# A change to a kernel

A Trainium2 kernel in raw Bass. Each change is traced through the code before it is run; then its result is given, and at the end why.

## The inputs

From the reference program:

~~~python
kernel_name = 'mk_decoder_preln_d2_seqx_r4_e7abf7'
~~~

The reference program's inputs, by name, type and shape:

~~~text
x: float32 [4, 512, 512]
ctx_1024: float32 [4, 512, 256]
L0_attn_in_proj_w: float32 [2048, 512]
L0_attn_conv_w: float32 [1024, 4]
L0_attn_conv_b: float32 [1024]
L0_attn_x_proj_w: float32 [160, 1024]
L0_attn_dt_ln_w: float32 [128]
L0_attn_B_ln_w: float32 [16]
L0_attn_C_ln_w: float32 [16]
L0_attn_dt_proj_w: float32 [1024, 128]
L0_attn_dt_bias: float32 [1024]
L0_attn_A_log: float32 [1024, 16]
L0_attn_D_skip: float32 [1024]
L0_attn_out_proj_w: float32 [512, 1024]
L0_xattn_Wq: float32 [512, 2048]
L0_xattn_Wk: float32 [256, 2048]
L0_xattn_Wv: float32 [256, 2048]
L0_xattn_Wo: float32 [2048, 512]
L0_xattn_gq: float32 [128]
L0_xattn_gk: float32 [128]
L0_ffn_gate_w: float32 [8, 512]
L0_ffn_W: float32 [512, 512]
L0_ffn_atoms: float32 [64, 4096]
L0_ffn_expert_atom_weights: float32 [8, 64]
L0_ffn_importance: float32 [8, 4096]
L0_ffn_mask_idx: int32 [4096]
L1_attn_Wq: float32 [512, 512]
L1_attn_Wk: float32 [512, 512]
L1_attn_Wv: float32 [512, 512]
L1_attn_Wo: float32 [512, 512]
L1_xattn_Wq: float32 [512, 512]
L1_xattn_bq: float32 [512]
L1_xattn_Wk: float32 [256, 512]
L1_xattn_bk: float32 [512]
L1_xattn_Wv: float32 [256, 512]
L1_xattn_bv: float32 [512]
L1_xattn_Wkv_dca: float32 [256, 1024]
L1_xattn_bkv_dca: float32 [1024]
L1_xattn_qn_w: float32 [32]
L1_xattn_qn_b: float32 [32]
L1_xattn_kn_w: float32 [32]
L1_xattn_kn_b: float32 [32]
L1_xattn_kn_dca_w: float32 [32]
L1_xattn_kn_dca_b: float32 [32]
L1_xattn_Wo: float32 [512, 512]
L1_xattn_bo: float32 [512]
L1_ffn_gate_w: float32 [12, 512]
L1_ffn_w1: float32 [12, 64, 512]
L1_ffn_w2: float32 [12, 512, 64]
L1_ffn_w3: float32 [12, 64, 512]
~~~

## The kernel

This version passes the check below. Parts that the changes do not touch are left out, as marked.

~~~python
import math
from contextlib import ExitStack, contextmanager
import numpy as np
import concourse.bass as bass
from concourse import mybir
F32 = mybir.dt.float32
BF16 = mybir.dt.bfloat16
I32 = mybir.dt.int32
U32 = mybir.dt.uint32
ALU = mybir.AluOpType
ACT = mybir.ActivationFunctionType
AX_X = mybir.AxisListType.X
ABSMAX = bass.bass_isa.ReduceOp.absmax
ds = bass.ds
P = 128
NB = 4
S = 512
H = 512
T = NB * S
TT = S // P
HC = H // P
# ... lines 22 to 24 left out
def section(nc, *names):
    with ExitStack() as ctx:
        sems = [ctx.enter_context(nc.semaphore(n, num=FIRST_SEM + k)) for k, n in enumerate(names)]
        with nc.Block() as block:
            yield (block, *sems)
        nc.all_engine_barrier(sems_to_clear=range(FIRST_SEM, FIRST_SEM + len(names)))
class Order:
    def __init__(self, eng, sem):
        self.eng, self.sem, self.n = eng, sem, 0
    def after(self, ins):
        ins.then_inc(self.sem, 1)
        self.n += 1
        self.eng.wait_ge(self.sem, self.n)
# ... lines 38 to 41 left out
def along(ap, n):
    return ap.unsqueeze(2).broadcast_to([ap.shape[0], ap.shape[1], n])
def rsqrt(dve, own, r, v, t):
    own.after(dve.tensor_scalar(t.bitcast(I32), v.bitcast(I32), 1, None, ALU.logical_shift_right))
    own.after(dve.tensor_scalar(r.bitcast(I32), t.bitcast(I32), -1.0, float(0x5F3759DF), ALU.mult, ALU.add))
    for _ in range(4):
        own.after(dve.tensor_tensor(t, r, r, ALU.mult))
        own.after(dve.scalar_tensor_tensor(out=t, in0=t, scalar=-0.5, in1=v, op0=ALU.mult, op1=ALU.mult))
        own.after(dve.scalar_tensor_tensor(out=r, in0=t, scalar=1.5, in1=r, op0=ALU.add, op1=ALU.mult))
# ... lines 51 to 53 left out
        def _(pool):
            pool.memset(ident[:], 0.0).then_inc(s_pool, 1)
            pool.wait_ge(s_pool, 1)
            pool.affine_select(out=ident[:], in_=ident[:], compare_op=ALU.not_equal, fill=1.0, base=0,
                               pattern=[[-1, P]], channel_multiplier=1).then_inc(s_pool, 1)
        @block.vector
        def _(dve):
            dve.wait_ge(s_pool, 2)
            dve.tensor_copy(identb[:], ident[:])
def norm_all(nc, tag, xa, xT, ident, quant=None, loads=(), rows=None, gate=None, keep=None):
# ... lines 64 to 68 left out
        xn = keep if keep is not None else ctx.enter_context(nc.sbuf_tensor(f"xn_{tag}", [P, RX, H], F32))
        st = ctx.enter_context(nc.sbuf_tensor(f"st_{tag}", [P, NT, 6], F32))
        mv = ctx.enter_context(nc.sbuf_tensor(f"mv_{tag}", [P, NT, 2], F32))
        rs = ctx.enter_context(nc.sbuf_tensor(f"rs_{tag}", [P, 3, NT], F32))
        ps = ctx.enter_context(nc.psum_tensor(f"nps_{tag}", [P, R, H], F32))
# ... lines 74 to 173 left out
        def sb(name, shape, dt, c=ctx):
            return c.enter_context(nc.sbuf_tensor(name, shape, dt))
# ... lines 176 to 190 left out
            wq = sb("wq", [P, HC, 2 * DIN], BF16, c2)
# ... lines 192 to 204 left out
    rows = CELLS // 4
    zeros = spread(zero[:], rows // P * NE0 // S)
# ... lines 207 to 215 left out
        def sb(name, shape, dt=F32):
            return ctx.enter_context(nc.sbuf_tensor(name, shape, dt))
        xn = sb("xn_m", [P, R, H])
        st = sb("st_m", [P, NT, 6])
# ... lines 220 to 240 left out
        ps = ctx.enter_context(nc.psum_tensor("nps_m", [P, R, H], F32))
# ... lines 242 to 462 left out
        ps = ctx.enter_context(nc.psum_tensor("ip_ps", [P, 2, NB * S], F32))
# ... lines 464 to 492 left out
            def _(pool):
                pool.memset(hs[:, :, :, 0:PAD], 0.0).then_inc(s_pad, 1)
                pool.wait_ge(s_mx, 1)
                pool.partition_all_reduce(mxa[:], mx[:], P, ABSMAX).then_inc(s_mxa, 1)
                add_cells(pool, rmw, s_sum, 0, CELL_STEPS[0])
# ... lines 498 to 619 left out
        def sb(name, shape, dt):
            return ctx.enter_context(nc.sbuf_tensor(name, shape, dt))
        ps = ctx.enter_context(nc.psum_tensor("xp_ps", [P, TT, 512], F32))
# ... lines 623 to 625 left out
        sq = sb("xp_sq", [P, TT, XP], F32)
# ... lines 627 to 630 left out
        parts = ((0, RK), (RK, NS), (RK + NS, NS))
# ... lines 632 to 634 left out
            def _(pool):
                add_cells(pool, rmw, s_sum, CELL_STEPS[0], CELL_STEPS[1])
            @block.sync
            def _(sp):
                for b in range(NB):
                    sp.wait_ge(s_be, b + 1)
                    sp.dma_start(bcd[:, b * S:(b + 1) * S], bct[:, b * S:(b + 1) * S]).then_inc(s_st, 16)
                sp.wait_ge(s_st, 16 * NB)
# ... lines 643 to 709 left out
KC = CC // P
# ... lines 711 to 715 left out
        def sb(name, shape, dt=F32):
            return ctx.enter_context(nc.sbuf_tensor(name, shape, dt))
# ... lines 718 to 727 left out
            def _(pool):
                add_cells(pool, rmw, s_sum, CELL_STEPS[1], CELL_STEPS[2])
                pool.wait_ge(rmw[-1], 16 * ST)
# ... lines 731 to 819 left out
def scan(nc, A, xa, u, gate, dsk, a_neg, soft, sgd, bcd, kv, ssk, ident):
    N = TILES * NCH
    dtd, dud = soft
    keys, values, _ = kv
    PIECES = 4
    with ExitStack() as ctx:
        def sb(name, shape, dt=F32):
            return ctx.enter_context(nc.sbuf_tensor(name, shape, dt))
        cT = sb("kv_cT", [P, 2, KC, S])
        wkv = sb("kv_w", [P, 2, 2, KC, 2 * XD])
        stage = sb("kv_out", [P, PIECES, S])
        sq = sb("kv_sq", [P, 2, S])
# ... lines 832 to 841 left out
        yps = ctx.enter_context(nc.psum_tensor("y_ps", [P, 2, S], F32))
        dA = ctx.enter_context(nc.psum_tensor("sc_dA", [P, 2, NG, S], F32))
# ... lines 844 to 847 left out
            def _(dve):
                dve.memset(hot[:], 0.0).then_inc(s_lift, 1)
                dve.wait_ge(s_lift, 1)
                dve.memset(hot[:, STEPS - 1:STEPS], 1.0)
                dve.memset(lift[:, 0:1], 128.0 - MAGIC)
                dve.memset(lift[:, 1:2], 255.0)
                dve.tensor_scalar(dsk[:], dsk[:], 1.0 / (S_U * S_B * S_C), None, ALU.mult)
# ... lines 855 to 887 left out
                def context(b):
                    if b >= 2:
                        sp.wait_ge(s_kmm, PIECES * CT * (b - 1))
                    sp.dma_start(cT[:, b % 2], A["ctxT"][:, b * S:(b + 1) * S].rearrange("(c p) t -> p c t",
                                                                                         p=P)).then_inc(s_c[b % 2], 16)
# ... lines 893 to 946 left out
                def squares(k, i):
                    n = (2 * (k % CT) + i) * NB + k // CT
                    pe.wait_ge(s_ksq, 2 * k + i + 1)
                    pe.matmul(skp[0:STEPS, :], hot[:, STEPS - 1 - n:2 * STEPS - 1 - n], sq[:, i, :],
                              start=(k == 0 and i == 0), stop=(k == TILES - 1 and i == 1)).then_inc(s_kss, 1)
# ... lines 952 to 1105 left out
        ps = ctx.enter_context(nc.psum_tensor("op_ps", [P, 8, H], F32))
# ... lines 1107 to 1110 left out
            def _(sp):
                for b in range(NB):
                    sp.dma_start(xa[:, b * TT:(b + 1) * TT, :], x_dram[:, b * TT:(b + 1) * TT, :]).then_inc(s_x[b], 16)
                sp.wait_ge(s_rk, 1)
                sp.dma_start(rkd, rk[:, 0, :]).then_inc(s_rkst, 16)
                for b in range(NB):
                    sp.wait_ge(s_x[b], 16)
                sp.wait_ge(s_rkst, 16)
            @block.tensor
            def _(pe):
                for t in range(NB * TT):
                    if t >= 8:
                        pe.wait_ge(s_out, t - 7)
                    for c in range(CT):
                        ins = pe.matmul(ps[:, t % 8, :], yq[:, c, t * P:(t + 1) * P], owq[:, c, :],
                                        start=(c == 0), stop=(c == CT - 1))
                    ins.then_inc(s_mm, 1)
# ... lines 1128 to 1140 left out
def cross0(nc, A, xa, ident, table, d, keys, values, rkd):
    with ExitStack() as ctx:
        def sb(name, shape, dt=F32):
            return ctx.enter_context(nc.sbuf_tensor(name, shape, dt))
        xT = sb("c0_xT", [P, HC, T])
        wq = sb("c0_wq", [P, 2, HC, XD])
        wo = sb("c0_wo", [P, 2, H])
# ... lines 1148 to 1151 left out
        sq = sb("c0_sq", [P, S])
        kT = sb("c0_kT", [P, 2, S])
# ... lines 1154 to 1161 left out
        var, nwt, rqr, rq, mx, bias, l, rl = (sm[:, i, :] for i in range(8))
# ... lines 1163 to 1165 left out
        ps = ctx.enter_context(nc.psum_tensor("c0_ps", [P, 8, S], F32))
# ... lines 1167 to 1169 left out
            def _(dve):
                dve.memset(ones[:], 1.0)
                dve.tensor_tensor(gqk[:], g2[:, 0:1], g2[:, 1:2], ALU.mult)
        with section(nc, "c0_q", "c0_qe", "c0_ssq", "c0_var", "c0_S", "c0_bias", "c0_exp", "c0_PT", "c0_PTa", "c0_PTd",
# ... lines 1174 to 1232 left out
                def squares(n):
                    pe.wait_ge(s_qe, n + 1)
                    for j in range(TT):
                        ins = pe.matmul(ps[:, QB, j:j + 1], sq[:, j * P:(j + 1) * P], ones[:], start=True, stop=True)
                    ins.then_inc(s_ssq, 1)
# ... lines 1238 to 1279 left out
                def project(n):
                    act.wait_ge(s_q, n + 1)
                    if n:
                        act.wait_ge(s_S, n)
                    act.activation(sq[:], ps[:, QB, :], ACT.Square)
                    act.activation(qT[:], ps[:, QB, :], ACT.Copy, scale=gqk[:]).then_inc(s_qe, 1)
# ... lines 1286 to 1300 left out
            def _(dve):
# ... lines 1302 to 1311 left out
                def summed(n):
# ... lines 1313 to 1322 left out
                for n in range(STEPS):
                    dve.wait_ge(s_S, n + 1)
                    own.after(dve.tensor_reduce(mx, ps[:, SB:SB + TT, :], AX_X, ALU.max))
                    dve.scalar_tensor_tensor(out=bias, in0=mx, scalar=-1.0, in1=rq, op0=ALU.mult,
                                             op1=ALU.mult).then_inc(s_bias, 1)
# ... lines 1328 to 1331 left out
                    dve.wait_ge(s_exp, n + 1)
                    if n:
                        dve.wait_ge(s_ye, TT * n)
                    own.after(dve.reciprocal(rl, l))
                    dve.wait_ge(s_PT, n * TT + 1)
                    dve.tensor_copy(pT[:, 0, :], ps[:, SB, :]).then_inc(s_PTd, 1)
                    if n + 1 < STEPS:
# ... lines 1339 to 1345 stand in the diff
    with ExitStack() as ctx:
        def sb(name, shape, dt=F32):
            return ctx.enter_context(nc.sbuf_tensor(name, shape, dt))
        s_x = [held.enter_context(nc.semaphore(f"e0_x{q}")) for q in range(XR)]
# ... lines 1350 to 1358 stand in the diff
        yt = sb("e0_yt", [P, YR, H])
        gy = sb("e0_gy", [P, GR, H])
# ... lines 1361 to 1364 left out
        it = sb("e0_it", [P, NTT, NE0])
        rw = sb("e0_rw", [P, 4, NTT])
        M = sb("e0_M", [P, NA, NE0])
        pre = sb("e0_pre", [P, NE0, NA])
        tot = sb("e0_tot", [P, NE0, NA])
        keep = sb("e0_keep", [P, NE0, NA])
# ... lines 1371 to 1381 left out
        tei = sb("e0_tei", [P, TL], I32)
        dst = sb("e0_dst", [P, 3, NA])
        dsi = sb("e0_dsi", [P, 3, NA], I32)
        row_u = sb("e0_row", [P, NA], U32)
        low = sb("e0_low", [P, NA, P], BF16)
        high = sb("e0_high", [P, NA, 2, TL], BF16)
        number = sb("e0_number", [P, TL])
        ids = sb("e0_ids", [P, TL], U32)
        cum = ctx.enter_context(nc.psum_tensor("e0_cum", [P, 2, NA * NE0], F32))
# ... lines 1391 to 1408 stand in the diff
                pool.iota(it[:], pattern=[[0, NTT], [1, NE0]], base=0, channel_multiplier=0,
# ... lines 1410 to 1430 left out
                pool.wait_ge(s_row, 1)
                for q in range(YR):
                    pool.wait_ge(s_st[q], 16 * len(range(q, TL, YR)))
                for n in range(NA):
# ... lines 1435 to 1438 left out
                    pool.indirect_dma_start(gy[:, n % GR, :], None, parts,
                                            bass.IndirectOffsetOnAxis(ap=row_u[:, a:a + 1], axis=0)
# ... lines 1441 to 1455 stand in the diff
                        pe.wait_ge(s_xe, i - 1)
                    for c in range(HC):
                        ins = pe.transpose(xps[:, i % 2, c, :], xs[:, i % XR, c * P:(c + 1) * P], ident[:])
                    ins.then_inc(s_xT, 1)
                turned(0)
                for i in range(TL):
                    if i + 1 < TL:
                        turned(i + 1)
                    pe.wait_ge(s_xe, i + 1)
                    pe.wait_ge(s_de, i + 1)
                    if i >= 2:
                        pe.wait_ge(s_ye, i - 1)
                    for c in range(HC):
# ... lines 1469 to 1478 stand in the diff
                    if i >= 2:
# ... lines 1480 to 1485 stand in the diff
                own.after(dve.tensor_scalar(lg[:].rearrange("p j e -> p (j e)"), lps[:, 0:NTT * NE0], -50.0, 50.0,
# ... lines 1487 to 1494 left out
                dve.wait_ge(s_it, 1)
                for k in range(2):
                    ins = dve.tensor_tensor(M[:, k * NTT:(k + 1) * NTT, :], it[:], along(tf[:, :, k], NE0), ALU.is_equal)
                ins.then_inc(s_M, 1)
# ... lines 1499 to 1538 left out
                def turned(i):
                    dve.wait_ge(s_xT, i + 1)
                    if i >= 2:
                        dve.wait_ge(s_y, i - 1)
                    dve.tensor_copy(xsT[:, i % 2], xps[:, i % 2]).then_inc(s_xe, 1)
                turned(0)
                for i in range(TL):
                    if i + 1 < TL:
                        turned(i + 1)
                    dve.wait_ge(s_y, i + 1)
                    if i >= YR:
                        dve.wait_ge(s_st[i % YR], 16 * (i // YR))
                    dve.tensor_copy(yt[:, i % YR, :], yps[:, i % 2, :]).then_inc(s_ye, 1)
                for n in range(NA):
# ... lines 1553 to 1555 left out
                        dve.wait_ge(s_out, n)
# ... lines 1557 to 1563 stand in the diff
        w = {n: sb(f"a1_{n}", [P, HC, H]) for n in ("wq", "wk", "wvT", "wo")}
        xT = sb("a1_xT", [P, HC, T])
        xn = sb("a1_xn", [P, NB * TT, H])
# ... lines 1567 to 1579 stand in the diff
                    for c in range(HC):
                        ins = pe.matmul(ps[:, 4 * (b % 2) + m, lo:S], lhs(c), rhs(c), start=(c == 0), stop=(c == HC - 1))
                    ins.then_inc(sig, 1)
                def grams(b):
                    for m in range(HC):
                        if b >= 2:
                            pe.wait_ge(s_ye, (b - 2) * HC + m + 1)
                        product(b, m, lambda j: xn[:, b * TT + j, m * P:(m + 1) * P],
                                lambda j: xn[:, b * TT + j, m * P:S], s_mG, m * P)
                def mirrored(b):
                    for m in range(1, HC):
                        pe.wait_ge(s_G, b * HC + m + 1)
# ... lines 1592 to 1623 left out
            def _(act):
# ... lines 1625 to 1628 left out
                def exps(b):
                    for m in range(HC):
                        act.wait_ge(s_bias, b * HC + m + 1)
                        act.activation(prob[:, b % 2, m, :], ps[:, 4 * (b % 2) + m, :], ACT.Exp, scale=HEAD1 ** -0.5,
                                       bias=sm[:, b % 2, 1, m:m + 1], accum_out=sm[:, b % 2, 2, m:m + 1]).then_inc(s_exp, 1)
# ... lines 1634 to 1641 left out
            def _(dve):
# ... lines 1643 to 1651 left out
                def maxima(b):
                    mx, bias = sm[:, b % 2, 0, :], sm[:, b % 2, 1, :]
# ... lines 1654 to 1657 left out
                def scaled(b):
# ... lines 1659 to 1663 left out
                    for m in range(HC):
                        dve.tensor_scalar(wor[:, b % 2, m, :], w["wo"][:, m, :], rl[:, m:m + 1], None, ALU.mult).then_inc(s_wr, 1)
                def added(b):
                    for m in range(HC):
                        dve.wait_ge(s_mY, b * HC + m + 1)
                        xt = xa[:, b * TT + m, :]
                        dve.tensor_tensor(xt, ps[:, 4 * (b % 2) + m, :], xt, ALU.add).then_inc(s_ye, 1)
                for b0 in range(0, NB, 2):
# ... lines 1672 to 1675 left out
                    for b in (b0, b0 + 1):
                        maxima(b)
# ... lines 1678 to 1690 stand in the diff
        wo = sb("c1_wo", [P, HC, H])
        xT = sb("c1_xT", [P, HC, T])
        kT = sb("c1_kT", [P, NB, HC, S])
# ... lines 1694 to 1780 stand in the diff
                    act.wait_ge(s_T, i * HC + g + 1)
                    src = ps[:, 4 + g, :]
                    if what == "q":
                        act.activation(xT[:, g, b * S:(b + 1) * S], src, ACT.Identity, scale=aff[:, 0:1],
                                       bias=aff[:, 1:2]).then_inc(s_te, 1)
                    else:
                        act.activation(kT[:, b, g, 0:MAIN], src[:, 0:MAIN], ACT.Identity, scale=aff[:, 2:3],
# ... lines 1788 to 1857 stand in the diff
    pr = ctx.enter_context(nc.sbuf_tensor("h1_p", [P, RING, 2, S], F32))
# ... lines 1859 to 1861 left out
    sm = ctx.enter_context(nc.sbuf_tensor("h1_sm", [P, RING, 4, 2, 2], F32))
# ... lines 1863 to 1878 left out
    with section(nc, "h1_S", "h1_bias", "h1_exp", "h1_rl", "h1_pd", "h1_T", "h1_ea", "h1_O", "h1_Oe", "h1_Y", "h1_ye",
                 "h1_own") as (block, s_S, s_bias, s_exp, s_rl, s_pd, s_T, s_ea, s_O, s_Oe, s_Y, s_ye, s_own):
        @block.tensor
        def _(pe):
            def scores(s):
                b, g, j, heads = place(s)
                if s >= 2:
                    pe.wait_ge(s_exp, s - 1)
                for i, h in enumerate(heads):
                    rows = slice(h * HD, (h + 1) * HD)
# ... lines 1889 to 1993 left out
NTT = NB * TT
XR1, YR1 = 6, 4
def experts1(nc, A, rows, parts, xa, out, ident, held):
    NA = SLOTS * NTT
    TL = 2 * NE1
    assert CAP <= ROOM
    with ExitStack() as ctx:
        def sb(name, shape, dt=F32):
            return ctx.enter_context(nc.sbuf_tensor(name, shape, dt))
        s_x = [held.enter_context(nc.semaphore(f"e1_x{q}")) for q in range(XR1)]
        s_g = [held.enter_context(nc.semaphore(f"e1_g{q}")) for q in range(GR)]
        gw = sb("e1_gw", [P, HC, NE1])
        w13 = sb("e1_w13", [P, HC, NE1, 2 * FE])
        w2 = sb("e1_w2", [FE, NE1, H])
        lps = ctx.enter_context(nc.psum_tensor("e1_lps", [P, S], F32))
# ... lines 2009 to 2030 left out
        keep = sb("e1_keep", [P, NE1, NA])
# ... lines 2032 to 2038 left out
        dst = sb("e1_dst", [P, 8, SLOTS, NTT])
# ... lines 2040 to 2044 left out
        ps = ctx.enter_context(nc.psum_tensor("e1_ps", [P, 7, S], F32))
# ... lines 2046 to 2051 left out
        with section(nc, "e1_it", "e1_cen", "e1_exs", "e1_M", "e1_cum", "e1_low", "e1_lst", "e1_ids", "e1_row", "e1_xT", "e1_xe",
# ... lines 2053 to 2166 left out
            def _(dve):
# ... lines 2168 to 2223 left out
                def turned(e):
                    dve.wait_ge(s_xT, 2 * (e + 1))
                    if e >= 2:
                        dve.wait_ge(s_h, e - 1)
                    dve.tensor_copy(xsT[:, e % 2], turned_ps(e)).then_inc(s_xe, 1)
# ... lines 2229 to 2250 left out
def program(nc, A, out):
    x_dram = A["x"].rearrange("b (j p) c -> p (b j) c", p=P)
    table = nc.dram_tensor("sparse_table", (CELLS + P, NE0), F32, kind="Internal").ap()
    rows = nc.dram_tensor("token_rows", (T, H), F32, kind="Internal").ap()
    soft = tuple(nc.dram_tensor(n, (NB * CT, P, S), F32, kind="Internal").ap() for n in ("scan_dt", "scan_dtu"))
    keys = nc.dram_tensor("cross_keys", (XH * NB, P, S), F32, kind="Internal").ap()
    values = nc.dram_tensor("cross_values", (XH * NB, P, TT, XD), F32, kind="Internal").ap()
# ... lines 2258 to 2263 stand in the diff
        identb = ctx.enter_context(nc.sbuf_tensor("identb", [P, P], BF16))
        constants(nc, ident, identb)
# ... lines 2266 to 2273 left out
        xa = ctx.enter_context(nc.sbuf_tensor("xa", [P, NB * TT, H], F32))
        with ExitStack() as c2:
            u = c2.enter_context(nc.sbuf_tensor("u", [P, CT, T], BF16))
            gate = c2.enter_context(nc.sbuf_tensor("gate", [P, CT, T], BF16))
            owq = c2.enter_context(nc.sbuf_tensor("owq", [P, CT, H], BF16))
            dtq = c2.enter_context(nc.sbuf_tensor("dtq", [P, T], BF16))
            zero = c2.enter_context(nc.sbuf_tensor("zero", [P, S], F32))
            mamba(nc, A, x_dram, xa, u, gate, owq, dtq, zero, rmw, soft, sgd, bcd, (keys, values, rkd), ident,
                  identb)
# ... lines 2283 to 2291 stand in the diff
    c = np.ascontiguousarray
    d = {"x": i["x"]}
# ... lines 2294 to 2316 left out
    def apart(x):
        x = x.reshape(x.shape[:-1] + (NH1, 2, HD))
        return x[..., 0, :].reshape(x.shape[:-3] + (H,)), x[..., 1, :].reshape(x.shape[:-3] + (H,))
# ... lines 2320 to 2325 stand in the diff
        d["c1_" + n] = i["L1_xattn_" + m]
    d["c1_aff"] = c(np.stack([np.tile(i["L1_xattn_" + n], HG) for n in ("qn_w", "qn_b", "kn_w", "kn_b", "kn_dca_w",
# ... lines 2328 to 2333 left out
def kernel(**inputs):
# ... lines 2335 to 2337 left out
    arrays, A = {}, {}
    for name, a in _laid_out(inputs).items():
        arrays[f"in_{name}_dram"] = a
        A[name] = nc.dram_tensor(f"in_{name}_dram", a.shape, mybir.dt.from_np(a.dtype), kind="ExternalInput").ap()
# ... lines 2342 to 2345 left out
~~~

## The check

Each version is built for the chip and then run in the instruction-level simulator with its race detector on. The run must end, and the outputs must be finite and agree with the reference within bounds. A version can fail by a data race, a semaphore race, a deadlock, NaN or inf, wrong values, a read of memory that it has not written, or a refusal by the build. The simulator fills memory that was never written with NaN and refuses most reads of bytes that still belong to an earlier tile.

## Change 1, to the kernel above

~~~diff
--- before.py
+++ after.py
@@ -1339,7 +1339,13 @@
                         deviations(n + 1)
                 summed(STEPS - 1)
 XR, YR, GR = 4, 3, 8
-def experts0(nc, A, d, rows, parts, xa, ident, held):
+NH1, HD, DCA = 16, 32, 16
+MAIN = S - DCA
+HG = P // HD
+LAST = MAIN - (TT - 1) * P
+HALVES = 2 * NB * TT
+EARLY = (2, 6, 8)
+def experts0(nc, A, d, rows, parts, xa, ident, held, raw_kv):
     NTT = NB * TT
     NA = 2 * NTT
     TL = 2 * T // P + NE0 - 1
@@ -1350,9 +1356,17 @@
         s_g = [held.enter_context(nc.semaphore(f"e0_g{q}")) for q in range(GR)]
         gw = sb("e0_gw", [P, HC, NE0])
         lps = ctx.enter_context(nc.psum_tensor("e0_lps", [P, S], F32))
+        wkv = sb("k1_w", [P, 4, KC, H])
+        cT = sb("k1_cT", [P, 2, KC, S])
+        cl = sb("k1_cl", [P, 2, 2, KC, P])
+        def context(b):
+            return [(cT[:, b % 2], A["ctxT"][:, b * S:(b + 1) * S].rearrange("(c p) t -> p c t", p=P)),
+                    (cl[:, b % 2], A["c1_cl"][b])]
         with ExitStack() as c2:
             xT = c2.enter_context(nc.sbuf_tensor("e0_xT", [P, HC, T], F32))
-            norm_all(nc, "e0", xa, xT, ident, rows=rows, gate=(gw, A["e0_gwT"].rearrange("(c p) e -> p c e", p=P), lps))
+            norm_all(nc, "e0", xa, xT, ident, rows=rows, gate=(gw, A["e0_gwT"].rearrange("(c p) e -> p c e", p=P), lps),
+                     loads=[(wkv[:], A["c1_wkv"])] + context(0) + context(1))
+        stage = sb("k1_out", [P, 3, H])
         de = sb("e0_de", [P, 2, HC, H])
         xs = sb("e0_xs", [P, XR, H])
         xsT = sb("e0_xsT", [P, 2, HC, P])
@@ -1391,18 +1405,36 @@
         lst = ctx.enter_context(nc.psum_tensor("e0_lst", [P, 2, TL], F32))
         xps = ctx.enter_context(nc.psum_tensor("e0_xps", [P, 2, HC, P], F32))
         yps = ctx.enter_context(nc.psum_tensor("e0_yps", [P, 2, H], F32))
-        with section(nc, "e0_it", "e0_M", "e0_cum", "e0_df", "e0_e2", "e0_rw", "e0_tei", "e0_low", "e0_lst",
+        banks = (xps[:, 0].rearrange("p c t -> p (c t)"), xps[:, 1].rearrange("p c t -> p (c t)"), yps[:, 1, :], yps[:, 0, :])
+        with section(nc, "k1_mm", "k1_ev", "k1_c0", "k1_c1", "k1_st0", "k1_st1", "k1_st2", "e0_it", "e0_M", "e0_cum", "e0_df", "e0_e2", "e0_rw", "e0_tei", "e0_low", "e0_lst",
                      "e0_ids", "e0_row", "e0_xT", "e0_xe", "e0_de", "e0_y", "e0_ye", "e0_out", "e0_own", "e0_ownp",
                      *(f"e0_st{q}" for q in range(YR))) as (
-                block, s_it, s_M, s_cum, s_df, s_e2, s_rw, s_tei, s_low, s_lst, s_ids, s_row, s_xT, s_xe, s_de, s_y,
+                block, s_kmm, s_kev, s_c0, s_c1, s_k0, s_k1, s_k2, s_it, s_M, s_cum, s_df, s_e2, s_rw, s_tei, s_low, s_lst, s_ids, s_row, s_xT, s_xe, s_de, s_y,
                 s_ye, s_out, s_own, s_ownp, *s_st):
+            s_c, s_kst = (s_c0, s_c1), (s_k0, s_k1, s_k2)
             @block.sync
             def _(sp):
+                def stored(n):
+                    sp.wait_ge(s_kev, n + 1)
+                    sp.dma_start(raw_kv[n // 2, n % 2], stage[:, n % 3, :]).then_inc(s_kst[n % 3], 16)
+                def following(b):
+                    sp.wait_ge(s_kmm, 2 * TT * (b - 1))
+                    for to, src in context(b):
+                        sp.dma_start(to, src).then_inc(s_c[b % 2], 16)
+                for n in range(EARLY[-1]):
+                    stored(n)
+                following(2)
                 for i in range(TL):
                     sp.wait_ge(s_ye, i + 1)
                     sp.dma_start(parts[i * P:(i + 1) * P, :], yt[:, i % YR, :]).then_inc(s_st[i % YR], 16)
+                for n in range(EARLY[-1], HALVES):
+                    stored(n)
+                    if n + 1 == 4 * TT:
+                        following(3)
                 for q in range(YR):
                     sp.wait_ge(s_st[q], 16 * len(range(q, TL, YR)))
+                for q in range(3):
+                    sp.wait_ge(s_kst[q], 16 * len(range(q, HALVES, 3)))
             @block.gpsimd
             def _(pool):
                 own = Order(pool, s_ownp)
@@ -1441,15 +1473,35 @@
                                             ).then_inc(s_g[n % GR], 16)
             @block.tensor
             def _(pe):
+                def product(n):
+                    i, (b, j) = n % 2, divmod(n // 2, TT)
+                    if b >= 2 and n % (2 * TT) == 0:
+                        pe.wait_ge(s_c[b % 2], 32)
+                    if n >= 4:
+                        pe.wait_ge(s_kev, n - 3)
+                    if j < TT - 1:
+                        pairs = [(cT[:, b % 2, c, j * P:(j + 1) * P], wkv[:, i, c, :]) for c in range(KC)]
+                    else:
+                        pairs = [(cl[:, b % 2, m, c, :], wkv[:, 2 * m + i, c, :]) for m in range(2) for c in range(KC)]
+                    for k, (lhs, rhs) in enumerate(pairs):
+                        ins = pe.matmul(banks[n % 4], lhs, rhs, start=(k == 0), stop=(k == len(pairs) - 1))
+                    ins.then_inc(s_kmm, 1)
+                for n in range(EARLY[0]):
+                    product(n)
                 pe.wait_ge(s_it, 1)
                 pe.wait_ge(s_M, 1)
                 pe.matmul(cum[:, 0, :], ones[:], M[:].rearrange("p a e -> p (a e)"), start=True, stop=True)
                 pe.matmul(cum[:, 1, :], tri[:], M[:].rearrange("p a e -> p (a e)"), start=True, stop=True).then_inc(s_cum, 1)
+                for n in range(EARLY[0], EARLY[1]):
+                    product(n)
                 for a in range(NA):
                     pe.wait_ge(s_low, a * 4 // NA + 1)
                     ins = pe.matmul(lst[:].rearrange("p k i -> p (k i)"), low[:, a, :],
                                     high[:, a].rearrange("p k i -> p (k i)"), start=(a == 0), stop=(a == NA - 1))
                 ins.then_inc(s_lst, 1)
+                for n in range(EARLY[1], EARLY[2]):
+                    product(n)
+                pe.wait_ge(s_kev, EARLY[2])
                 def turned(i):
                     pe.wait_ge(s_x[i % XR], 16 * (i // XR + 1))
                     if i >= 2:
@@ -1469,10 +1521,23 @@
                         ins = pe.matmul(yps[:, i % 2, :], xsT[:, i % 2, c, :], de[:, i % 2, c, :], start=(c == 0),
                                         stop=(c == HC - 1))
                     ins.then_inc(s_y, 1)
+                for n in range(EARLY[2], HALVES):
+                    if n == EARLY[2] + 2:
+                        pe.wait_ge(s_ye, TL)
+                    product(n)
             @block.scalar
             def _(act):
+                def taken(n):
+                    act.wait_ge(s_kmm, n + 1)
+                    if n >= 3:
+                        act.wait_ge(s_kst[n % 3], 16 * (n // 3))
+                    act.activation(stage[:, n % 3, :], banks[n % 4], ACT.Copy).then_inc(s_kev, 1)
+                for n in range(EARLY[0]):
+                    taken(n)
                 act.wait_ge(s_df, 1)
                 act.activation(rw[:, 1, :], rw[:, 0, :], ACT.Exp).then_inc(s_e2, 1)
+                for n in range(EARLY[0], EARLY[2]):
+                    taken(n)
                 act.wait_ge(s_tei, 1)
                 for i in range(TL):
                     e = act.value_load(tei[0:1, i:i + 1], min_val=0, max_val=NE0 - 1)
@@ -1480,6 +1545,8 @@
                         act.wait_ge(s_y, i - 1)
                     act.activation(de[:, i % 2], d[:, :, ds(e, 1), :].rearrange("p c a r -> p (c a) r"),
                                    ACT.Copy).then_inc(s_de, 1)
+                for n in range(EARLY[2], HALVES):
+                    taken(n)
             @block.vector
             def _(dve):
                 own = Order(dve, s_own)
@@ -1557,7 +1624,7 @@
                     dve.scalar_tensor_tensor(out=xa[:, j, :], in0=gy[:, n % GR, :], scalar=rw[:, 2 + k, j:j + 1],
                                              in1=xa[:, j, :], op0=ALU.mult, op1=ALU.add).then_inc(s_out, 1)
 HEAD1 = 16
-def attn1(nc, A, xa, ident):
+def attn1(nc, A, xa, ident, raw_kv, kn, vn, kst):
     with ExitStack() as ctx:
         def sb(name, shape, dt=F32):
             return ctx.enter_context(nc.sbuf_tensor(name, shape, dt))
@@ -1567,13 +1634,72 @@
         mats = sb("a1_mats", [P, 2, 2, HC, H])
         wor = sb("a1_wor", [P, 2, HC, H])
         sm = sb("a1_sm", [P, 2, 4, HC])
-        norm_all(nc, "a1", xa, xT, ident, keep=xn, loads=[
-            (w[n][:], A[f"a1_{n}"].rearrange("(c p) n -> p c n", p=P)) for n in ("wq", "wk", "wvT", "wo")])
+        bk = sb("k1_bk", [P, 2, H])
+        bv = sb("k1_bv", [P, 2, H])
+        loads = [(w[n][:], A[f"a1_{n}"].rearrange("(c p) n -> p c n", p=P)) for n in ("wq", "wk", "wvT", "wo")]
+        for dst, main, second in ((bk, "c1_bk", "c1_bkd"), (bv, "c1_bv", "c1_bvd")):
+            loads += [(dst[:, 0, :], A[main].partition_broadcast(P)),
+                      (dst[0:LAST, 1, :], A[main].partition_broadcast(LAST)),
+                      (dst[LAST:P, 1, :], A[second].partition_broadcast(DCA))]
+        norm_all(nc, "a1", xa, xT, ident, keep=xn, loads=loads)
+        kb = sb("k1_kb", [P, 3, H])
+        vb = sb("k1_vb", [P, 3, H])
+        ksq = sb("k1_sq", [P, H])
+        mean = sb("k1_mean", [P, NH1])
         ps = ctx.enter_context(nc.psum_tensor("a1_ps", [P, 8, S], F32))
         gram, keyed, prob, zed, vo = (mats[:, :, i] for i in (0, 1, 0, 1, 0))
-        with section(nc, "a1_mG", "a1_G", "a1_tr", "a1_low", "a1_mU", "a1_U", "a1_mS", "a1_bias", "a1_exp", "a1_wr", "a1_mZ",
+        with section(nc, "k1_kd", "k1_vd", "k1_ss", "k1_own", *(f"k1_kl{q}" for q in range(3)), *(f"k1_vl{q}" for q in range(3)),
+                     *(f"k1_ks{q}" for q in range(3)), *(f"k1_vs{q}" for q in range(3)), "a1_mG", "a1_G", "a1_tr", "a1_low", "a1_mU", "a1_U", "a1_mS", "a1_bias", "a1_exp", "a1_wr", "a1_mZ",
                      "a1_Z", "a1_mV", "a1_V", "a1_mY", "a1_ye", "a1_own") as (
-                block, s_mG, s_G, s_tr, s_low, s_mU, s_U, s_mS, s_bias, s_exp, s_wr, s_mZ, s_Z, s_mV, s_V, s_mY, s_ye, s_own):
+                block, s_kd, s_vd, s_ss, s_kown, *sems):
+            s_kl, s_vl, s_ks, s_vs = (sems[3 * i:3 * i + 3] for i in range(4))
+            s_mG, s_G, s_tr, s_low, s_mU, s_U, s_mS, s_bias, s_exp, s_wr, s_mZ, s_Z, s_mV, s_V, s_mY, s_ye, s_own = sems[12:]
+            @block.sync
+            def _(sp):
+                def load(t):
+                    q = t % 3
+                    if t >= 3:
+                        sp.wait_ge(s_ks[q], 16 * (t // 3))
+                        sp.wait_ge(s_vs[q], 16 * (t // 3))
+                    sp.dma_start(kb[:, q, :], raw_kv[t, 0]).then_inc(s_kl[q], 16)
+                    sp.dma_start(vb[:, q, :], raw_kv[t, 1]).then_inc(s_vl[q], 16)
+                for t in range(2):
+                    load(t)
+                for t in range(NB * TT):
+                    if t + 2 < NB * TT:
+                        load(t + 2)
+                    q = t % 3
+                    sp.wait_ge(s_vd, t + 1)
+                    sp.dma_start(vn[t], vb[:, q, :]).then_inc(s_vs[q], 16)
+                    sp.wait_ge(s_kd, t + 1)
+                    sp.dma_start(kn[t], kb[:, q, :]).then_inc(s_ks[q], 16)
+                for q in range(3):
+                    sp.wait_ge(s_ks[q], 16 * len(range(q, NB * TT, 3)))
+                    sp.wait_ge(s_vs[q], 16 * len(range(q, NB * TT, 3)))
+            @block.gpsimd
+            def _(pool):
+                own = Order(pool, s_kown)
+                parts = ksq[:].rearrange("p (h d) -> p h d", d=HD)
+                def summed(x, to):
+                    n = HD // 2
+                    while n:
+                        out = parts[:, :, 0:n] if n > 1 else to
+                        own.after(pool.tensor_tensor(out, x[:, :, 0:n], x[:, :, n:2 * n], ALU.add))
+                        x, n = parts, n // 2
+                for t in range(NB * TT):
+                    q, part = t % 3, t % TT // (TT - 1)
+                    heads = kb[:, q, :].rearrange("p (h d) -> p h d", d=HD)
+                    pool.wait_ge(s_vl[q], 16 * (t // 3 + 1))
+                    pool.tensor_tensor(vb[:, q, :], vb[:, q, :], bv[:, part, :], ALU.add).then_inc(s_vd, 1)
+                    pool.wait_ge(s_kl[q], 16 * (t // 3 + 1))
+                    own.after(pool.tensor_tensor(kb[:, q, :], kb[:, q, :], bk[:, part, :], ALU.add))
+                    summed(heads, mean[:].unsqueeze(2))
+                    own.after(pool.tensor_scalar(mean[:], mean[:], 1.0 / HD, None, ALU.mult))
+                    pool.tensor_tensor(heads, heads, along(mean[:], HD), ALU.subtract).then_inc(s_kd, 1)
+                    pool.wait_ge(s_kd, t + 1)
+                    own.after(pool.tensor_tensor(ksq[:], kb[:, q, :], kb[:, q, :], ALU.mult))
+                    summed(parts, kst[:, 0, t * NH1:(t + 1) * NH1].unsqueeze(2))
+                pool.sem_inc(s_ss, 1)
             @block.tensor
             def _(pe):
                 def product(b, m, lhs, rhs, sig, lo=0):
@@ -1678,13 +1804,13 @@
                         scaled(b)
                     for b in (b0, b0 + 1):
                         copies(b, vo, s_mV, s_V)
+                    if b0 + 2 == NB:
+                        dve.wait_ge(s_ss, 1)
+                        own.after(dve.tensor_scalar(kst[:, 0, :], kst[:, 0, :], 1.0 / HD, 1e-6, ALU.mult, ALU.add))
+                        rsqrt(dve, own, kst[:, 1, :], kst[:, 0, :], kst[:, 2, :])
                     for b in (b0, b0 + 1):
                         added(b)
-NH1, HD, DCA = 16, 32, 16
-MAIN = S - DCA
-HG = P // HD
-LAST = MAIN - (TT - 1) * P
-def cross1(nc, A, xa, ident):
+def cross1(nc, A, xa, ident, kn, vn, kst):
     with ExitStack() as ctx:
         def sb(name, shape, dt=F32, c=ctx):
             return c.enter_context(nc.sbuf_tensor(name, shape, dt))
@@ -1694,87 +1820,75 @@
         v = sb("c1_v", [P, NB, TT, H])
         with ExitStack() as c2:
             wq = sb("c1_wq", [P, HC, H], c=c2)
-            wkv = sb("c1_wkv", [P, 4, KC, H], c=c2)
             bq = sb("c1_bq", [P, H], c=c2)
             bo = sb("c1_bo", [P, H], c=c2)
-            bk = sb("c1_bk", [P, 2, H], c=c2)
-            bv = sb("c1_bv", [P, 2, H], c=c2)
             aff = sb("c1_aff", [P, 6], c=c2)
-            cT = sb("c1_cT", [P, KC, T], c=c2)
-            cl = sb("c1_cl", [P, NB, 2, KC, P], c=c2)
-            loads = [(cT[:], A["ctxT"].rearrange("(c p) t -> p c t", p=P)),
-                     (wq[:], A["c1_wq"].rearrange("(c p) n -> p c n", p=P)),
-                     (wo[:], A["c1_wo"].rearrange("(c p) n -> p c n", p=P)),
-                     (wkv[:], A["c1_wkv"]), (aff[:], A["c1_aff"]),
-                     (bq[:], A["c1_bq"].partition_broadcast(P)), (bo[:], A["c1_bo"].partition_broadcast(P))]
-            for dst, main, second in ((bk, "c1_bk", "c1_bkd"), (bv, "c1_bv", "c1_bvd")):
-                loads += [(dst[:, 0, :], A[main].partition_broadcast(P)),
-                          (dst[0:LAST, 1, :], A[main].partition_broadcast(LAST)),
-                          (dst[LAST:P, 1, :], A[second].partition_broadcast(DCA))]
-            norm_all(nc, "c1", xa, xT, ident, loads=loads)
-            qkv1(nc, wq, wkv, bq, bo, bk, bv, aff, xT, cT, cl, kT, v, xa, ident, c2)
+            kr = sb("c1_kr", [P, 2, TT, H], c=c2)
+            norm_all(nc, "c1", xa, xT, ident, loads=[
+                (wq[:], A["c1_wq"].rearrange("(c p) n -> p c n", p=P)),
+                (bq[:], A["c1_bq"].partition_broadcast(P)),
+                (kr[:, 0], kn[0:TT].rearrange("t p n -> p t n")),
+                (kr[:, 1], kn[TT:2 * TT].rearrange("t p n -> p t n")),
+                (bo[:], A["c1_bo"].partition_broadcast(P)), (aff[:], A["c1_aff"])])
+            qkv1(nc, A, wq, bq, bo, wo, aff, xT, kr, kn, vn, kst, kT, v, xa, ident, c2)
         with ExitStack() as c2:
             heads1(nc, xT, kT, v, wo, xa, ident, c2)
-def qkv1(nc, wq, wkv, bq, bo, bk, bv, aff, xT, cT, cl, kT, v, xa, ident, ctx):
+def qkv1(nc, A, wq, bq, bo, wo, aff, xT, kr, kn, vn, kst, kT, v, xa, ident, ctx):
     ps = ctx.enter_context(nc.psum_tensor("q1_ps", [P, 8, S], F32))
-    raw_q = ctx.enter_context(nc.sbuf_tensor("q1_raw", [P, TT, H], F32))
-    raws = (v[:, NB - 1], raw_q[:])
+    qr = ctx.enter_context(nc.sbuf_tensor("q1_raw", [P, 2, TT, H], F32))
+    sq = ctx.enter_context(nc.sbuf_tensor("q1_sqr", [P, TT, H], F32))
     st = ctx.enter_context(nc.sbuf_tensor("q1_st", [P, 3, TT * NH1], F32))
     mw = ctx.enter_context(nc.sbuf_tensor("q1_mw", [P, HC * NH1], F32))
-    UNITS = [(what, b) for b in range(NB) for what in ("k", "q", "v")]
-    TURNS = [(what, b) for b in range(NB) for what in ("k", "q")]
-    def squared(i):
-        return wq[:] if i == len(TURNS) - 1 else kT[:, NB - 1]
-    with section(nc, "q1_wk", "q1_wq", "q1_cl", "q1_mm", "q1_ev", "q1_sq", "q1_nrm", "q1_T", "q1_te", "q1_own") as (
-            block, s_wk, s_wq, s_cl, s_mm, s_ev, s_sq, s_nrm, s_T, s_te, s_own):
+    TURNS = [("k", 0), ("k", 1), ("q", 0), ("k", 2), ("q", 1), ("k", 3), ("q", 2), ("q", 3)]
+    with section(nc, "q1_wq", "q1_mm", "q1_ev", "q1_sq", "q1_nrm", "q1_kn", "q1_T", "q1_te", "q1_own", "q1_v", "q1_kl0",
+                 "q1_kl1") as (block, s_wq, s_mm, s_ev, s_sq, s_nrm, s_kn, s_T, s_te, s_own, s_v, s_kl0, s_kl1):
+        s_kl = (s_kl0, s_kl1)
+        @block.sync
+        def _(sp):
+            sp.dma_start(wo[:], A["c1_wo"].rearrange("(c p) n -> p c n", p=P)).then_inc(s_v, 16)
+            for b in range(2, NB):
+                sp.wait_ge(s_T, (TURNS.index(("k", b - 2)) + 1) * HC)
+                sp.dma_start(kr[:, b % 2], kn[b * TT:(b + 1) * TT].rearrange("t p n -> p t n")).then_inc(s_kl[b % 2], 16)
+            sp.dma_start(v[:].rearrange("p b j n -> p (b j) n"), vn.rearrange("t p n -> p t n")).then_inc(s_v, 16)
+            sp.wait_ge(s_v, 32)
         @block.tensor
         def _(pe):
-            def project(what, b):
-                n = UNITS.index((what, b))
-                if n == 0:
-                    pe.wait_ge(s_wk, 1)
-                    pe.wait_ge(s_cl, 1)
-                if n == 1:
+            def project(b):
+                if b == 0:
                     pe.wait_ge(s_wq, 1)
-                i = 0 if what == "k" else 1
                 for j in range(TT):
                     t = b * S + j * P
-                    if what == "q":
-                        pairs = [(xT[:, c, t:t + P], wq[:, c, :]) for c in range(HC)]
-                    elif j < TT - 1:
-                        pairs = [(cT[:, c, t:t + P], wkv[:, i, c, :]) for c in range(KC)]
-                    else:
-                        pairs = [(cl[:, b, m, c, :], wkv[:, 2 * m + i, c, :]) for m in range(2) for c in range(KC)]
-                    if n:
-                        pe.wait_ge(s_ev, (n - 1) * TT + j + 1)
-                    for k, (lhs, rhs) in enumerate(pairs):
-                        ins = pe.matmul(ps[:, j, :], lhs, rhs, start=(k == 0), stop=(k == len(pairs) - 1))
+                    if b:
+                        pe.wait_ge(s_ev, (b - 1) * TT + j + 1)
+                    for c in range(HC):
+                        ins = pe.matmul(ps[:, j, :], xT[:, c, t:t + P], wq[:, c, :], start=(c == 0), stop=(c == HC - 1))
                     ins.then_inc(s_mm, 1)
             def turned(what, b):
                 i = TURNS.index((what, b))
-                pe.wait_ge(s_nrm, i + 1)
+                src = (kr if what == "k" else qr)[:, b % 2]
+                pe.wait_ge(s_kn if what == "k" else s_nrm, b + 1)
                 for g in range(HC):
                     if i:
                         pe.wait_ge(s_te, (i - 1) * HC + g + 1)
                     for j in range(TT):
-                        ins = pe.transpose(ps[:, 4 + g, j * P:(j + 1) * P], raws[i % 2][:, j, g * P:(g + 1) * P], ident[:])
+                        ins = pe.transpose(ps[:, 4 + g, j * P:(j + 1) * P], src[:, j, g * P:(g + 1) * P], ident[:])
                     ins.then_inc(s_T, 1)
-            project("k", 0)
-            for b in range(NB):
-                project("q", b)
-                turned("k", b)
-                project("v", b)
+            turned("k", 0)
+            project(0)
+            turned("k", 1)
+            for b in range(1, NB):
+                project(b)
+                turned("q", b - 1)
                 if b + 1 < NB:
-                    project("k", b + 1)
-                turned("q", b)
+                    turned("k", b + 1)
+            turned("q", NB - 1)
         @block.scalar
         def _(act):
-            def squares(what, b):
-                i = TURNS.index((what, b))
-                act.wait_ge(s_ev, (UNITS.index((what, b)) + 1) * TT)
-                if i:
-                    act.wait_ge(s_nrm, i)
-                act.activation(squared(i), raws[i % 2], ACT.Square).then_inc(s_sq, 1)
+            def squares(b):
+                act.wait_ge(s_ev, (b + 1) * TT)
+                if b:
+                    act.wait_ge(s_nrm, b)
+                act.activation(sq[:], qr[:, b % 2], ACT.Square).then_inc(s_sq, 1)
             def turned(what, b):
                 i = TURNS.index((what, b))
                 for g in range(HC):
@@ -1788,70 +1902,55 @@
                                        bias=aff[:, 3:4])
                         act.activation(kT[:, b, g, MAIN:S], src[:, MAIN:S], ACT.Identity, scale=aff[:, 4:5],
                                        bias=aff[:, 5:6]).then_inc(s_te, 1)
-            squares("k", 0)
-            for b in range(NB):
-                squares("q", b)
-                turned("k", b)
+            turned("k", 0)
+            squares(0)
+            turned("k", 1)
+            for b in range(1, NB):
+                turned("q", b - 1)
                 if b + 1 < NB:
-                    squares("k", b + 1)
-                turned("q", b)
+                    turned("k", b + 1)
+                squares(b)
+            turned("q", NB - 1)
         @block.gpsimd
         def _(pool):
-            pool.memset(cl[:, :, 0, :, LAST:P], 0.0)
-            pool.memset(cl[:, :, 1, :, 0:LAST], 0.0)
-            for b in range(NB):
-                end = (b + 1) * S
-                pool.tensor_copy(cl[:, b, 0, :, 0:LAST], cT[:, :, end - P:end - DCA])
-                ins = pool.tensor_copy(cl[:, b, 1, :, LAST:P], cT[:, :, end - DCA:end])
-            ins.then_inc(s_cl, 1)
             for t in range(NB * TT):
                 pool.tensor_tensor(xa[:, t, :], xa[:, t, :], bo[:], ALU.add)
         @block.vector
         def _(dve):
             own = Order(dve, s_own)
-            def centre(w, n, sig=None):
+            def centre(w, n):
                 heads = w.rearrange("p (h d) -> p h d", d=HD)
                 own.after(dve.tensor_reduce(mw[:, 0:n], heads, AX_X, ALU.add))
                 own.after(dve.tensor_scalar(mw[:, 0:n], mw[:, 0:n], 1.0 / HD, None, ALU.mult))
-                ins = dve.tensor_tensor(heads, heads, along(mw[:, 0:n], HD), ALU.subtract)
-                if sig is None:
-                    own.after(ins)
-                else:
-                    ins.then_inc(sig, 1)
-                    dve.wait_ge(sig, 1)
-            def taken(what, b):
-                n = UNITS.index((what, b))
-                if what != "v" and b:
-                    dve.wait_ge(s_T, (TURNS.index((what, b)) - 1) * HC)
+                return dve.tensor_tensor(heads, heads, along(mw[:, 0:n], HD), ALU.subtract)
+            def keyed(b):
+                if b >= 2:
+                    dve.wait_ge(s_kl[b % 2], 16)
+                x = kr[:, b % 2].rearrange("p j (h d) -> p (j h) d", d=HD)
+                r = kst[:, 1, b * TT * NH1:(b + 1) * TT * NH1]
+                dve.tensor_tensor(x, x, along(r, HD), ALU.mult).then_inc(s_kn, 1)
+            def taken(b):
+                if b >= 2:
+                    dve.wait_ge(s_T, (TURNS.index(("q", b - 2)) + 1) * HC)
                 for j in range(TT):
-                    dve.wait_ge(s_mm, n * TT + j + 1)
-                    if what == "q":
-                        dst, bias = raws[1][:, j, :], bq[:]
-                    elif what == "k":
-                        dst, bias = raws[0][:, j, :], bk[:, j // (TT - 1), :]
-                    else:
-                        dst, bias = v[:, b, j, :], bv[:, j // (TT - 1), :]
-                    dve.tensor_tensor(dst, ps[:, j, :], bias, ALU.add).then_inc(s_ev, 1)
-            def normalise(what, b):
-                i = TURNS.index((what, b))
-                x = raws[i % 2].rearrange("p j (h d) -> p (j h) d", d=HD)
-                dve.wait_ge(s_sq, i + 1)
-                own.after(dve.tensor_reduce(st[:, 0, :], squared(i).rearrange("p j (h d) -> p (j h) d", d=HD), AX_X, ALU.add))
+                    dve.wait_ge(s_mm, b * TT + j + 1)
+                    dve.tensor_tensor(qr[:, b % 2, j, :], ps[:, j, :], bq[:], ALU.add).then_inc(s_ev, 1)
+            def normalise(b):
+                x = qr[:, b % 2].rearrange("p j (h d) -> p (j h) d", d=HD)
+                dve.wait_ge(s_sq, b + 1)
+                own.after(dve.tensor_reduce(st[:, 0, :], sq[:].rearrange("p j (h d) -> p (j h) d", d=HD), AX_X, ALU.add))
                 own.after(dve.tensor_scalar(st[:, 0, :], st[:, 0, :], 1.0 / HD, 1e-6, ALU.mult, ALU.add))
                 rsqrt(dve, own, st[:, 2, :], st[:, 0, :], st[:, 1, :])
                 dve.tensor_tensor(x, x, along(st[:, 2, :], HD), ALU.mult).then_inc(s_nrm, 1)
-                dve.wait_ge(s_nrm, i + 1)
-            centre(bk[:].rearrange("p a n -> p (a n)"), 2 * NH1)
-            centre(wkv[:, 0].rearrange("p c n -> p (c n)"), KC * NH1)
-            centre(wkv[:, 2].rearrange("p c n -> p (c n)"), KC * NH1, s_wk)
-            centre(bq[:], NH1)
-            centre(wq[:].rearrange("p c n -> p (c n)"), HC * NH1, s_wq)
+            keyed(0)
+            own.after(centre(bq[:], NH1))
+            centre(wq[:].rearrange("p c n -> p (c n)"), HC * NH1).then_inc(s_wq, 1)
+            keyed(1)
             for b in range(NB):
-                taken("k", b)
-                normalise("k", b)
-                taken("q", b)
-                normalise("q", b)
-                taken("v", b)
+                taken(b)
+                normalise(b)
+                if b + 2 < NB:
+                    keyed(b + 2)
 def heads1(nc, qT, kT, v, wo, xa, ident, ctx):
     RING = 4
     ps = ctx.enter_context(nc.psum_tensor("h1_ps", [P, 8, S], F32))
@@ -2258,6 +2357,9 @@
     rkd = nc.dram_tensor("cross_rk", (XH * NB, S), F32, kind="Internal").ap()
     sgd = nc.dram_tensor("scan_gate", (CT, P, T), F32, kind="Internal").ap()
     bcd = nc.dram_tensor("scan_bc", (2 * NS, T), BF16, kind="Internal").ap()
+    raw_kv = nc.dram_tensor("cross1_raw", (NB * TT, 2, P, H), F32, kind="Internal").ap()
+    kn = nc.dram_tensor("cross1_keys", (NB * TT, P, H), F32, kind="Internal").ap()
+    vn = nc.dram_tensor("cross1_values", (NB * TT, P, H), F32, kind="Internal").ap()
     parts = nc.dram_tensor("expert_rows", ((2 * T // P + NE0 - 1) * P, H), F32, kind="Internal").ap()
     with ExitStack() as ctx:
         ident = ctx.enter_context(nc.sbuf_tensor("ident", [P, P], F32))
@@ -2283,9 +2385,11 @@
         with ExitStack() as c2:
             d = c2.enter_context(nc.sbuf_tensor("e0_d", [P, HC, NE0, H], F32))
             cross0(nc, A, xa, ident, table, d, keys, values, rkd)
-            experts0(nc, A, d, rows, parts, xa, ident, ctx)
-        attn1(nc, A, xa, ident)
-        cross1(nc, A, xa, ident)
+            experts0(nc, A, d, rows, parts, xa, ident, ctx, raw_kv)
+        with ExitStack() as c2:
+            kst = c2.enter_context(nc.sbuf_tensor("k1_st", [P, 3, NB * TT * NH1], F32))
+            attn1(nc, A, xa, ident, raw_kv, kn, vn, kst)
+            cross1(nc, A, xa, ident, kn, vn, kst)
         experts1(nc, A, rows, parts, xa, out.rearrange("b (j p) c -> p (b j) c", p=P), ident, ctx)
 def _laid_out(inputs):
     i = {k: np.asarray(v) for k, v in inputs.items()}
@@ -2320,6 +2424,10 @@
     k, v = apart(np.concatenate([i["L1_xattn_Wk"], i["L1_xattn_Wv"]], axis=-1))
     kd, vd = i["L1_xattn_Wkv_dca"][:, :H], i["L1_xattn_Wkv_dca"][:, H:]
     d["c1_wkv"] = c(np.stack([k, v, kd, vd]).reshape(4, KC, P, H).transpose(2, 0, 1, 3))
+    last = d["ctxT"].reshape(KC, P, NB, S)[:, :, :, S - P:].transpose(2, 1, 0, 3)
+    halves = np.zeros((NB, P, 2, KC, P), np.float32)
+    halves[:, :, 0, :, 0:LAST], halves[:, :, 1, :, LAST:P] = last[..., 0:LAST], last[..., LAST:P]
+    d["c1_cl"] = halves
     d["c1_bk"], d["c1_bv"] = (c(x) for x in apart(np.concatenate([i["L1_xattn_bk"], i["L1_xattn_bv"]])))
     d["c1_bkd"], d["c1_bvd"] = c(i["L1_xattn_bkv_dca"][:H]), c(i["L1_xattn_bkv_dca"][H:])
     for n, m in (("wq", "Wq"), ("wo", "Wo"), ("bq", "bq"), ("bo", "bo")):
~~~

### Trace

1. The diff, in its order.
- Header: `NH1..LAST` move up. `HALVES = 2*NB*TT` = 32 and `EARLY = (2, 6, 8)` are new.
- `experts0`: new SBUF `wkv`, `cT` (2 slots), `cl` (2 slots), `stage` (3 slots). Four `banks` alias `xps` and `yps`. Seven semaphores `k1_*` are added. SP, PE and ACT gain product/stored/taken work that writes DRAM `raw_kv`.
- `attn1`: new `bk`, `bv`, `kb` and `vb` (3 slots each), `ksq`, `mean`. New SP and Pool programs use 16 new semaphores. DVE runs an rsqrt on `kst`.
- `cross1`/`qkv1`: the K and V projections go. `kr` (2 slots), `qr` (2 slots), `sq`, new TURNS, loads from `kn` and `vn`.
- `program`: three DRAM tensors and `kst`. `_laid_out`: the input `c1_cl`.

2. `stage` ring in `experts0`. ACT `taken(n)` waits `s_kst[n % 3] >= 16*(n//3)`. For n=3 that is 16, store 0 landed; for n=31 it is slot 1, 160, the stores 1, 4, ..., 28 (ten of them). SP waits `s_kev >= n+1` before each store. Two stores on one semaphore are never in flight together, because store n+3 needs `taken(n+3)`, which needs store n. The final wait uses `len(range(q, HALVES, 3))`: 11, 11 and 10. This closes.

3. PSUM banks. `product(n)` for n>=4 waits `s_kev >= n-3`, the evacuation of n-4 from the same bank. Before the first transpose, `pe.wait_ge(s_kev, EARLY[2])` asks for all 8. After the expert loop, n=8 and n=9 use `xps`, whose last DVE copy is covered by `s_xe >= TL`. n=10 uses `yps[:, 1]` and n=11 `yps[:, 0]`, after `s_ye >= TL`. Each bank slice has 512 fp32 columns, one bank. Closed.

4. `cT` and `cl` slots. `following(2)` waits `s_kmm >= 8`, the end of batch 0. `following(3)` comes after `stored(15)` and waits 16, the end of batch 1. PE waits `s_c[b % 2] >= 32` at n=16 and n=24; two DMAs give exactly 32 on each semaphore, so the wait is full. Contexts 0 and 1 come through `norm_all`'s loads, as does `wkv`. `cl` arrives whole from the host with its zero halves.

5. Is there a cycle in `experts0`? SP first needs `s_kev` up to 8. PE gives products 0-1 at once, 2-5 after `s_cum`, 6-7 after `s_lst`. ACT takes 0-1, then waits `s_df`, then takes 2-7 before `s_tei`. The printed DVE lines do not wait on any `k1` semaphore. SP then does `following(2)` and the parts stores. At n=15 SP issues `following(3)`, and PE needs it only at n=24. No cycle is seen.

6. Names in the `attn1` section: `s_kd, s_vd, s_ss, s_kown` are four; twelve ring semaphores follow as `sems[0:12]`; `sems[12:]` holds 17 names against 17 targets. Matches.

7. SBUF in `attn1`, from the printed lines: weights 32768, xT 32768, xn 32768, xa 32768, mats 32768, wor 16384, bk and bv 8192, kb and vb 12288, ksq 2048, mean 64, kst 3072, identities 768, sm 128. The sum of these is 206784 bytes, under the roughly 208 KiB (212992) that the Trainium skill's "SBUF — State Buffer" page gives. For `experts0` CC, NE0 and some of its tensors are in omitted lines, so no total can be formed.

8. Pool tree in `attn1`. `summed` writes `parts[:, :, 0:16]` from x halves, then 8, 4, 2, and at n=1 writes `to`. Every step goes through `own.after`, so each waits for its predecessor. The sums over 32 elements are complete. `mean` is scaled, then subtracted, and `pool.wait_ge(s_kd, t + 1)` follows. Values are right.

9. `vb` ring. Pool's only access to `vb[:, q]` is the bias add, which increments `s_vd`. SP stores after `s_vd >= t+1`, and `load(t+3)` waits for that store through `s_vs[q]`. Every access is ordered before the refill.

10. `kb` ring. The accesses of Pool to `kb[:, q]` for tile t are the bias add, the first step of `summed(heads, ...)`, the subtract with `.then_inc(s_kd, 1)`, and then `own.after(pool.tensor_tensor(ksq[:], kb[:, q, :], kb[:, q, :], ALU.mult))`. The last read stands after the increment of `s_kd`. What orders it before the refill of the slot?

11. By hand for t=0. SP issues loads 0 and 1. In its trip 0 it issues load 2, waits `s_vd >= 1`, stores `vn[0]`, waits `s_kd >= 1`, stores `kn[0]`. In trip 1 the first act is `load(3)`, q=0: it waits `s_ks[0] >= 16` and `s_vs[0] >= 16`, then starts the DMA into `kb[:, 0, :]`. Both waits say only that the stores landed. The `kn[0]` store hangs on `s_kd = 1`, raised by the subtract.

12. Pool meanwhile passes its own `s_kd >= 1` and starts the squaring read of `kb[:, 0, :]`. That read increments `s_kown`, on which only Pool waits. SP's next news from Pool would be `s_vd >= 2`, which Pool issues after the squares of tile 0, but SP waits for it after `load(3)`, not before. So the squaring read and the write of load 3 have no order in either direction.

13. Could the store's latency serve as order? The store has a fixed cost near 2 µs and the Pool multiply over 512 elements is shorter, so the bytes would usually survive. That is timing, not a semaphore: Pool may start late, and nothing holds SP. The same pair repeats for a middle trip, t=6 against `load(9)` with `s_ks[0] >= 48`, and for the last, t=12 against `load(15)`. Stores reading `kb` beside the multiply are two reads and harmless.

14. `kst`: Pool writes row 0 in `summed`, each step awaited, then `sem_inc(s_ss, 1)`; DVE waits `s_ss >= 1` before scaling and `rsqrt`. Row 1 is read in `keyed` after the section barrier. Ordered.

15. `qkv1`. PE turns k0, k1, q0, k2, q1, k3, q2, q3, the order of TURNS; ACT uses the same. DVE `keyed(2)` waits for the refill of `kr[:, 0]`, which waits for `s_T` of k0. `squares(b)` waits `s_nrm >= b`, so `sq` and `st` are free for reuse; `taken(b)` for b>=2 waits for the transposes of q(b-2) out of the same `qr` slot. `s_v` is waited only at its full 32. `kn` and `vn` are complete by the end-of-section waits in `attn1`. No cycle and no second race is seen.

16. Weighing: the one fault found is the `kb` refill against the squaring read. It is absent from the happens-before order on every schedule, so a race detector that follows semaphores should report it in `attn1`, at tile 0 against load 3. The values themselves would probably have been right, and only a detector judging by actual overlap would let it by. Forecast: a data race in SBUF.

Verdict before the run: it fails with a data race (chance of passing: 10 in 100).

### Result

The version failed with a data race.

~~~text
RaceCondition: Single-core race (core 0)
WRITE(k1_kb) without proper synchronization with prior op READ(k1_kb) which is Pool instruction #619, but this WRITE is only synchronized with Pool instructions through #618. The current op is SDMA packets on HWDGE queue of SP (qSPDynamicHW) engines 0,1,2,3,4,5,6,7,8,9,10,11,12,13,14,15 (#823 on engine 0).
Prior Instruction I-21494 :  PL TensorTensor wait:S[k1_kd]>=1 out=[dt.float32@k1_sq_set:[[512, 128], [1, 512]]] in=[dt.float32@k1_kb_set:[[1536, 128], [1, 512]], dt.float32@k1_kb_set:[[1536, 128], [1, 512]]] op=AluOpType.mult  update:S[k1_own]++1
Current Instruction I-21357 :  SP DMACopy wait:S[k1_vs0]>=16 out=[dt.float32@k1_kb_set:[[1536, 128], [1, 512]]] in=[dt.float32@cross1_raw_set+393216:[[512, 128], [1, 512]]] queue=qSPDynamicHW mode=Copy oob_is_err=True cce_op=AluOpType.bypass single_packet=False ant_dge_precooked=True  update:S[k1_kl0]+=16
~~~

## Trying a fix

Steps 10 to 13 found this fault. Pool's `TensorTensor` waiting `k1_kd`>=1 is tile 0's squaring, instruction #619; the SP `DMACopy` after `k1_vs0`>=16 is `load(3)`, since 393216 = 3*2*128*512. A repair must raise `s_kd` from the last read of `kb`.

~~~diff
--- before.py
+++ after.py
@@ -1696,7 +1696,7 @@
                     summed(heads, mean[:].unsqueeze(2))
                     own.after(pool.tensor_scalar(mean[:], mean[:], 1.0 / HD, None, ALU.mult))
-                    pool.tensor_tensor(heads, heads, along(mean[:], HD), ALU.subtract).then_inc(s_kd, 1)
+                    own.after(pool.tensor_tensor(heads, heads, along(mean[:], HD), ALU.subtract))
+                    pool.tensor_tensor(ksq[:], kb[:, q, :], kb[:, q, :], ALU.mult).then_inc(s_kd, 1)
                     pool.wait_ge(s_kd, t + 1)
-                    own.after(pool.tensor_tensor(ksq[:], kb[:, q, :], kb[:, q, :], ALU.mult))
                     summed(parts, kst[:, 0, t * NH1:(t + 1) * NH1].unsqueeze(2))
                 pool.sem_inc(s_ss, 1)
~~~

The subtract is awaited through `s_kown`, and the squaring then raises `s_kd`. The `kn` store therefore follows both, and `load(t + 3)` follows the store. `s_kd` still rises once per tile, `s_kown` still 13 times, and `summed(parts, ...)` still starts after the squares. No buffer or wait cycle is added. What remains is a fault hidden behind this one in `qkv1`, or in lines left out; the trace found none there. Chance of passing: 88 in 100.

The patched version passed the check.

The run confirms that the race on `kb` is gone and that no other fault showed under the check; the patched version was not run on a chip. The patch cures the fault. It gives up the overlap of the `kn` store with the squaring. So the sentence before the patch that a repair must raise `s_kd` from the last read of `kb` is too strict. The code shows another place, not tried: for `t >= 3`, a wait in `load(t)` for `s_vd >= t - 1`, which Pool raises after tile t-3's squares.

## Why change 1 failed

The rule, from the message together with the code, is that a refill must be ordered after every reader of its slot, and not only after its last writer. Before the change no `kb` ring existed: K was projected inside `cross1`, and DVE rewrote its buffer for each batch behind a wait on `s_T`, with no DMA refill.

On a chip. The Trainium skill's overview page says that engines synchronise only through semaphores, so a chip has the same hole. If Pool's read came late, tile 3's raw keys would enter tile 0's sums of squares. The roughly 2 µs fixed cost of each DMA would probably make that rare; this was not run on a chip.

The trace in hindsight. Steps 10 to 12 decided it, and they hold. The recount agrees: 206784 bytes for the tensors listed in step 7; 48 for `load(9)` in step 13; 11, 11 and 10 stores in step 2; 17 names in step 6. Step 5 could speak only for the printed DVE lines when it found no `k1` wait, and step 7 gave no total for `experts0`. The patched version passed with those parts unchanged, which settles both doubts for the check. Step 13's answer, that store latency is timing and not order, is borne out: the detector did not accept it. The trace named no second fault, and the run of the patched version showed none.

To carry over. When a change adds a ring slot that is worked on in place, stored and refilled, check that the refill is ordered after the last instruction that reads the slot, and not merely after its last writer. The semaphore may be raised by that reader, or by a later instruction that is itself ordered after it.
